# A change to a kernel

A Trainium2 kernel in raw Bass. Each change is traced through the code before it is run; then its result is given, and at the end why.

## The inputs

The reference program's inputs, by name, type and shape:

~~~text
L0_attn_x: float32 [2, 1024, 128]
L0_attn_wq: float32 [1024, 128]
L0_attn_wk: float32 [1024, 128]
L0_attn_wv: float32 [1024, 128]
L0_attn_wo: float32 [128, 1024]
L0_ffn_router_w: float32 [128, 8]
L0_ffn_router_b: float32 [8]
L0_ffn_w1: float32 [8, 128, 256]
L0_ffn_b1: float32 [8, 256]
L0_ffn_w2: float32 [8, 256, 128]
L0_ffn_b2: float32 [8, 128]
L1_attn_qkv: float32 [384, 128]
L1_attn_wo: float32 [128, 128]
L1_ffn_fast_b: float32 [16, 16]
L1_ffn_w_fc: float32 [512, 128]
L1_ffn_w_proj: float32 [128, 512]
L1_ffn_u: float32 [512, 16]
L1_ffn_v: float32 [16, 128]
L1_ffn_gate: float32 []
~~~

## The kernel

This version passes the check below. Parts that the changes do not touch are left out, as marked.

~~~python
from contextlib import ExitStack
import numpy as np
import concourse.bass as bass
from concourse import mybir
F32 = mybir.dt.float32
BF16 = mybir.dt.bfloat16
U32 = mybir.dt.uint32
ALU = mybir.AluOpType
ACT = mybir.ActivationFunctionType
AX = mybir.AxisListType
P = 128
B, S, D = 2, 1024, 128
T = B * S
NT = T // P
ST = S // P
BANK = 512
TPB = BANK // P
NB = T // BANK
HEADS = 16
DH0 = 64
HPC = P // DH0
CH0 = HEADS // HPC
DH1 = D // HEADS
HPG = 4
G1 = HEADS // HPG
E, TOPK, F0 = 8, 2, 256
CAP = -(-T * TOPK * 5 // (E * 4))
FC0 = F0 // P
UNITS = FC0 * NB
F1 = 512
FC1 = F1 // P
RANK = 16
NPROB = 3
TBANKS = 3
PROJ1 = (0, 1, 2, 3, 6, 7)
QUEUED = 4
NMASK = 4
EPS = 1e-5
MASKED = -1e30
F32R = mybir.dt.float32r
PARTS = 3
STACK = PARTS * PARTS * DH1
KIB = 1024
REGION = 156
C_IDENT, C_CAUSAL, C_UPPER, C_IOTA, C_END = 0, 128, 256, 384, 392
def constant_table():
    c = np.zeros((P, C_END), np.float32)
    i = np.arange(P)
    c[:, C_IDENT:C_IDENT + P] = np.eye(P)
    c[:, C_CAUSAL:C_CAUSAL + P] = np.where(i[None, :] > i[:, None], MASKED, 0.0)
    c[:, C_UPPER:C_UPPER + P] = i[:, None] < i[None, :]
    c[:, C_IOTA:C_IOTA + E] = np.arange(E)
    return c
def rotary_table():
    inv = (1.0 / np.float32(10000.0) ** (np.arange(0, DH1, 2, dtype=np.float32) / np.float32(DH1))).astype(np.float32)
    angle = np.arange(S, dtype=np.float32)[None, :] * inv[:, None]
    cos, sin = np.cos(angle), np.sin(angle)
    cos8, sin8 = np.concatenate([cos, cos]), np.concatenate([-sin, sin])
    return np.ascontiguousarray(np.stack([np.tile(cos8, (HEADS, 1)), np.tile(sin8, (HEADS, 1))], 1), np.float32)
class Attention:
    def __init__(self, heads, turns, copies, project):
# ... lines 62 to 67 left out
        self.per = self.n // turns
# ... lines 69 to 77 left out
        self.ahead = len(self.rounds)
        for step in range(self.n + 8):
            if 2 <= step < self.n + 2:
                c, b, qt, h = self.items[step - 2]
                for k0 in range(0, qt + 1, TPB):
                    self.add(step, "T", (step - 2, k0, min(TPB, qt + 1 - k0)), [copies[len(self.rounds) % len(copies)]])
                self.round_of[step - 2] = len(self.rounds) - 1
            if project:
                c, at = divmod(step, self.per)
                for c2, b2, start in ((c, 1, 1), (c + 1, 0, self.per // B + 4)):
                    u, odd = divmod(at - start, 2)
                    if 0 <= u < 6 and not odd and c2 < turns:
                        self.project(step, c2, b2, u)
            self.done_by.append(dict(self.copied))
    def project(self, step, c, b, u):
        self.add(step, "P", (c, b, u // 2, u % 2), ["act"] if u // 2 == 2 else ["act", "dve"])
    def add(self, step, what, args, engines):
        for e in engines:
            self.copied[e] += 1
        self.at_step[step].append(len(self.rounds))
        self.rounds.append((what, args, {e: self.copied[e] for e in engines}))
    def group(self, i):
        return i // self.heads
    def ends_group(self, i):
        return 0 <= i < self.n and self.items[i][3] == self.heads - 1
    def projected(self, c, b, what, j, engine):
        return next(n for w, args, n in self.rounds if w == "P" and args == (c, b, what, j))[engine]
    def projection(self, c, b, what, j):
        return next(r for r, (w, args, _) in enumerate(self.rounds) if w == "P" and args == (c, b, what, j))
def shift(k, qt):
    n = (qt + 1) * P
    return BANK // 2 if k == 0 and BANK < n < BANK + BANK // 2 else 0
def stage_order(k):
    y = {"y moments": 0, "y norm": 1} if k == 2 else {"y moments": 0, "y norm": 0}
    x = {"x moments": 2, "x norm": 3} if k == 2 else {"x norm": 1, "x moments": 0}
    if k == 0 or k == 4:
        steps = x if k == 0 else {"y moments": 0, "y norm": 1}
    else:
        steps = {**y, **x} if k == 2 else {"y moments": 0, "x norm": 1, "y norm": 0, "x moments": 0}
    return [(what, step - lag) for step in range(NB + 3) for what, lag in steps.items() if 0 <= step - lag < NB]
def build(nc, x, w0, wo0, router_w, router_b, w1, b1, w2, b2, wl1, wo1, fast_bT, w_fc, w_proj, uT, v, gate,
          consts, rotary, out):
    with ExitStack() as ctx:
        def sb(name, shape, dt=F32):
            return ctx.enter_context(nc.sbuf_tensor(name, shape, dt))
        def sem(name):
            return ctx.enter_context(nc.semaphore(name))
        region_at = -(-nc.sbuf_base // 64) * 64
        sb("region", [P, (REGION * KIB + region_at - nc.sbuf_base) // 4 + 8])
        def at(kib, name, shape, dt=F32):
            return nc.alloc_sbuf_tensor_at(name, shape, dt, offset=region_at + kib * KIB)
        attnT = at(0, "attnT", [P, B, CH0, S])
        Qs = at(64, "Qs", [P, B, HPC, S], F32R)
        Kh = at(80, "Kh", [P, B, HPC, S], F32R)
        Kl = at(96, "Kl", [P, B, HPC, S], F32R)
        Ql = at(148, "Ql", [P, B, S], F32R)
        V0 = at(112, "V0", [P, B, ST, P])
        PT0 = at(120, "PT0", [P, 2, HPC, S])
        probs = at(136, "probs", [P, NPROB, S])
        yn = at(136, "yn", [P, 2, TPB, D])
        hT = at(0, "hT", [P, 2, FC0, T])
        acc = at(32, "acc", [P, NT, D])
        wgT = at(40, "wgT", [E, T])
        router = at(48, "router", [P, 8, NT, E])
        lg, ex, top, before, wgt, sel0, sel1, keep = (router[:, n, :, :] for n in range(8))
        idx = at(52, "idx", [P, NT, 8], U32)
        selb = at(53, "selb", [P, NT, E], BF16)
        beforeb = at(54, "beforeb", [P, NT, E], BF16)
        attn1T = at(0, "attn1T", [P, B, G1, S])
        V1 = at(32, "V1", [P, NT, P])
        Zb = at(40, "Zb", [P, NMASK, S], BF16)
        Sm = at(48, "Sm", [P, NMASK, S])
        cs = at(56, "cs", [P, 2, S])
        QS = at(64, "QS", [P, B, HPG, S], BF16)
        KS = at(80, "KS", [P, B, HPG, S], BF16)
        rot = at(96, "rot", [P, 8, S])
        PT1 = at(96, "PT1", [P, 2, HPG, S])
        parts = at(136, "parts", [P, 2, PARTS, S], BF16)
        xn = at(148, "xn", [P, NT, D])
        relu = at(0, "relu", [P, FC1, T])
        X = sb("X", [P, NT, D])
        xnT = sb("xnT", [P, T])
        stats = sb("stats", [P, 2, NT, 6])
        mv = sb("mv", [P, 2, NT, 2])
        rstd = sb("rstd", [P, 2, NT])
        power = sb("power", [P, TPB])
        cst = sb("cst", [P, C_END])
        identb = sb("identb", [P, P], BF16)
        causalb = sb("causalb", [P, P], BF16)
        upperb = sb("upperb", [P, P], BF16)
        onesb = sb("onesb", [P, P], BF16)
        onesf = sb("onesf", [1, P])
        ident = cst[:, C_IDENT:C_IDENT + P]
        den0 = sb("den0", [P, 2, HPC, ST])
        rden0 = sb("rden0", [P, HPC, ST])
        factorsT = sb("factorsT", [HPC * ST, P])
        den = sb("den", [P, 4, HPG])
        rden = sb("rden", [P, 2, HPG])
        rdb = sb("rdb", [P, 2, P])
        rs = sb("rs", [P, 2, P])
        nmax = sb("nmax", [P, 4])
        scratch = sb("scratch", [1, 3])
        m1 = sb("m1", [P, NT])
        idxf = sb("idxf", [P, NT, TOPK])
        gsum = sb("gsum", [P, NT])
        wcol = sb("wcol", [P, 2, NT])
        w0s = sb("w0s", [P, 3, P])
        wo0s = sb("wo0s", [P, CH0, D])
        rws = sb("rws", [P, E])
        rbs = sb("rbs", [1, E])
# ... lines 188 to 206 left out
        split = nc.dram_tensor("split", (2, PARTS, D, T), BF16, kind="Internal").ap()
        factors = nc.dram_tensor("factors", (CH0 * B, HPC, S), F32, kind="Internal").ap()
        pS = [ctx.enter_context(nc.psum_tensor(f"pS{i}", [P, 2 * BANK], F32)) for i in range(2)]
        pT = [ctx.enter_context(nc.psum_tensor(f"pT{i}", [P, BANK], F32)) for i in range(TBANKS)]
        pO = ctx.enter_context(nc.psum_tensor("pO", [P, BANK], F32))
# ... lines 212 to 219 left out
        const_ready = sem("const_ready")
        zeros_ready = sem("zeros_ready")
        st = [[sem(f"st_{w}{k}") for k in range(5)] for w in "yx"]
        var = [[sem(f"var_{w}{k}") for k in range(5)] for w in "yx"]
        rst = [[sem(f"rstd_{w}{k}") for k in range(5)] for w in "yx"]
        yn_ready = [sem(f"yn_ready{k}") for k in range(5)]
        x_added = [sem(f"x_added{k}") for k in range(5)]
        xn_ready = [sem(f"xn_ready{k}") for k in range(5)]
        tr_done = [sem(f"tr_done{k}") for k in range(5)]
        xnT_ready = [sem(f"xnT_ready{k}") for k in range(5)]
        y_done = [sem(f"y_done{k}") for k in range(5)]
        dens_inverted, turned, turned_copied, factors_out, factors_in, rescaled = (sem(n) for n in ("dens_inverted", "turned", "turned_copied", "factors_out", "factors_in", "rescaled"))
        names = ["s", "mx", "z", "p", "t", "cp_act", "cp_dve", "rd1", "rd", "o", "rs", "n"]
        A = [{n: sem(f"a{k}_{n}") for n in names} for k in range(2)]
        proj1, proj1_copied = sem("proj1"), sem("proj1_copied")
        pO_cleared = sem("pO_cleared")
        rope, rope_sin, part_a, part_v, part_stored = sem("rope"), sem("rope_sin"), sem("part_a"), sem("part_v"), [sem("part_stored0"), sem("part_stored1")]
        ld_stack = [sem("ld_stack0"), sem("ld_stack1")]
        b1_ready = sem("b1_ready")
        lg_done = sem("lg_done")
        r_ = sem("router_step")
        ex_ready = sem("ex_ready")
# ... lines 242 to 252 left out
        L = [Attention(HPC, CH0, ["act", "dve"], True), Attention(HPG, G1, ["act"], False)]
        block = ctx.enter_context(nc.Block())
        @block.sync
        def _(sp):
            for j in range(NB):
                sp.dma_start(X[:, j * TPB:(j + 1) * TPB, :],
                             x[j * BANK:(j + 1) * BANK, :].rearrange("(n p) d -> p n d", p=P)).then_inc(ld_x, 16)
            sp.dma_start(cst[:, :], consts).then_inc(ld_c, 16)
            sp.dma_start(w0s[:, :, :], w0[0, :, :, :]).then_inc(ld_w0, 16)
            for dst, src in ((wfc[:, :, :], w_fc.rearrange("(c p) d -> p c d", p=P)), (wpj[:, :], w_proj),
                             (wo0s[:, :, :], wo0.rearrange("(c p) d -> p c d", p=P)),
                             (rws[:, :], router_w), (rbs[:, :], router_b),
                             (b1s[:, :, :], b1), (b2s[:, :], b2),
                             (wl1s[:, :, :], wl1), (wo1s[:, :, :], wo1),
                             (fbs[:, :], fast_bT), (uTs[:, :], uT), (vs[:, :], v),
                             (gates[:, :], gate.to_broadcast([RANK, 1]))):
                sp.dma_start(dst, src).then_inc(ld_w, 16)
            for e in range(2):
                sp.dma_start(w1s[:, e, :], w1[e, :, :]).then_inc(ld_w1[e], 16)
                sp.dma_start(w2s[:, e, :, :], w2[e, :, :].rearrange("(c p) d -> p c d", p=P)).then_inc(ld_w2[e], 16)
            plan = L[0]
            def halves(c, b):
                lo, hi = slice(0, DH0), slice(DH0, P)
                sp.wait_ge(A[0]["cp_dve"], plan.projected(c, b, 0, 1, "dve"))
                sp.dma_start(Qs[hi, b, 0, :].bitcast(F32), Ql[lo, b, :].bitcast(F32)).then_inc(ld_half[b], 16)
                sp.dma_start(Qs[lo, b, 1, :].bitcast(F32), Ql[hi, b, :].bitcast(F32)).then_inc(ld_half[b], 16)
                sp.wait_ge(A[0]["cp_dve"], plan.projected(c, b, 1, 1, "dve"))
                for kx in (Kh, Kl):
                    sp.dma_start(kx[hi, b, 0, :].bitcast(F32), kx[lo, b, 0, :].bitcast(F32)).then_inc(ld_half[b], 16)
                    sp.dma_start(kx[lo, b, 1, :].bitcast(F32), kx[hi, b, 1, :].bitcast(F32)).then_inc(ld_half[b], 16)
            def spread(half):
                sp.wait_ge(turned_copied, half + 1)
                sp.dma_start(factors[half, :, :].rearrange("h (t q) -> (h t) q", q=P), factorsT[:, :]).then_inc(factors_out, 16)
                if half == 0:
                    sp.wait_ge(q_p, 5 * (FC1 + 1))
                else:
                    sp.wait_ge(rescaled, half)
                sp.wait_ge(factors_out, 16 * (half + 1))
                for h in range(HPC):
                    sp.dma_start(rsb0[h * DH0:(h + 1) * DH0, :], factors[half, h:h + 1, :].to_broadcast([DH0, S]))\
                        .then_inc(factors_in, 16)
            halves(0, 0)
# ... lines 295 to 313 left out
            def stacks(b, g):
                def heads(w, parts):
                    return split[w, parts, g * (HPG * DH1):(g + 1) * (HPG * DH1), b * S:(b + 1) * S]\
                        .rearrange("k (h d) s -> k d h s", h=HPG)
                for i in range(PARTS):
                    for j in range(PARTS):
                        row = (i * PARTS + j) * DH1
                        sp.dma_start(QS[row:row + DH1, b, :, :], heads(0, slice(i, i + 1)).rearrange("k d h s -> (k d) h s"))\
                            .then_inc(ld_stack[b], 16)
                        sp.dma_start(KS[row:row + DH1, b, :, :], heads(1, slice(j, j + 1)).rearrange("k d h s -> (k d) h s"))\
                            .then_inc(ld_stack[b], 16)
# ... lines 325 to 332 left out
            for g in range(G1 - 1):
                for b in range(B):
                    sp.wait_ge(A[1]["s"], g * L[1].per + (b + 1) * L[1].per // B)
                    stacks(b, g + 1)
            for j in range(NB):
# ... lines 338 to 342 left out
        def _(pool):
            def powers(k):
                for what, j in stage_order(k):
                    if what == "y moments":
                        power_of(k, 0, j)
                    if what == "y norm":
                        t = slice(j * TPB, (j + 1) * TPB)
                        pool.wait_ge(yn_ready[k], j + 1)
                        pool.tensor_tensor(X[:, t, :], X[:, t, :], yn[:, j % 2, :, :], ALU.add).then_inc(x_added[k], 1)
                    if what == "x moments":
                        power_of(k, 1, j)
            def power_of(k, w, j):
                r = rstd[:, w, j * TPB:(j + 1) * TPB]
                pool.wait_ge(var[w][k], j + 1)
                pool.tensor_tensor(r, r, power[:, :], ALU.pow).then_inc(rst[w][k], 1)
            pool.memset(power[:, :], -0.5).then_inc(zeros_ready, 1)
            pool.wait_ge(zeros_ready, 1)
            powers(0)
            pool.memset(onesb[:, :], 1.0).then_inc(zeros_ready, 1)
            pool.memset(onesf[:, :], 1.0).then_inc(zeros_ready, 1)
            steps = [0]
            def link(i):
                steps[0] += 1
                i.then_inc(q_p, 1)
                pool.wait_ge(q_p, steps[0])
            def ternary(w, n, t0, t1):
                scale, up, down = wsc[:, n:n + 1], half_up[:, n:n + 1], half_down[:, n:n + 1]
                pool.tensor_scalar(t0, w, up, None, ALU.is_gt)
                link(pool.tensor_scalar(t1, w, down, None, ALU.is_lt))
                link(pool.tensor_tensor(t0, t0, t1, ALU.subtract))
                link(pool.tensor_tensor(t0, t0, w, ALU.subtract))
                link(pool.tensor_tensor(t0, t0, w, ALU.add))
                link(pool.tensor_scalar(w, t0, scale, None, ALU.mult))
            pool.wait_ge(q_d, 4)
            for f in range(FC1):
                ternary(wfc[:, f, :], f, wq_t[:, 0, 0:D], wq_t[:, 1, 0:D])
            ternary(wpj[:, :], FC1, wq_t[:, 0, :], wq_t[:, 1, :])
            for half in range(CH0 * B):
                values = attnT[:, half % B, half // B, :]
                pool.wait_ge(A[0]["n"], (half + 1) * ST)
                pool.wait_ge(factors_in, 16 * HPC * (half + 1))
                pool.tensor_tensor(values, values, rsb0, ALU.mult).then_inc(rescaled, 1)
            powers(1)
            powers(2)
            pool.wait_ge(ld_rot, 16)
            for i in range(4):
                pool.wait_ge(proj1_copied, 5 * (i // 2 * 2 + 1) + i % 2 * 2 + 2)
                pool.tensor_tensor(rot[:, 2 * i + 1, :], rot[:, 2 * i + 1, :], cs[:, 1, :], ALU.mult).then_inc(rope_sin, 1)
            powers(3)
            powers(4)
        @block.scalar
        def _(act):
            def copies_T(k):
                for j in range(NB):
                    act.wait_ge(tr_done[k], j + 1)
                    nc.scalar.copy(xnT[:, j * BANK:(j + 1) * BANK], bank[4 + j]).then_inc(xnT_ready[k], 1)
            def projected(a, args, p):
                _, b, what, j = args
                cols = slice(j * BANK, (j + 1) * BANK)
                if what == 0:
                    nc.scalar.mul(Qs[0:DH0, b, 0, cols], p[0:DH0, :], DH0 ** -0.5)
                    i = nc.scalar.mul(Qs[DH0:P, b, 1, cols], p[DH0:P, :], DH0 ** -0.5)
                elif what == 1:
                    nc.scalar.copy(Kh[0:DH0, b, 0, cols], p[0:DH0, :])
                    i = nc.scalar.copy(Kh[DH0:P, b, 1, cols], p[DH0:P, :])
                else:
                    i = nc.scalar.copy(V0[:, b, j * TPB:(j + 1) * TPB, :], p)
                i.then_inc(a["cp_act"], 1)
            def factors_out(a, g):
                act.wait_ge(a["o"], g + 1)
                nc.scalar.copy(rs[:, g % 2, :], pO[:, P:2 * P]).then_inc(a["rs"], 1)
            def attention(k):
                a, plan = A[k], L[k]
                PT = PT0 if k == 0 else PT1
                for i in range(plan.n + QUEUED + 1):
                    if k == 1 and plan.ends_group(i - QUEUED):
                        factors_out(a, plan.group(i - QUEUED))
                    for r in plan.at_step[i]:
                        what, args, copies = plan.rounds[r]
                        if "act" not in copies:
                            continue
                        act.wait_ge(a["t"], r + 1)
                        if what == "P":
                            projected(a, args, pT[r % TBANKS][:, :])
                            continue
                        item, k0, nk = args
                        h, g = plan.items[item][3], plan.group(item)
                        if g >= 2:
                            act.wait_ge(a["o"], g - 1)
                        nc.scalar.copy(PT[:, g % 2, h, k0 * P:(k0 + nk) * P], pT[r % TBANKS][:, 0:nk * P])\
                            .then_inc(a["cp_act"], 1)
                    if i < plan.n:
                        _, b, qt, h = plan.items[i]
                        n, g = (qt + 1) * P, plan.group(i)
                        if i >= NPROB:
                            act.wait_ge(a["t"], plan.round_of[i - NPROB] + 1)
                        half, at_half = divmod(i, plan.per // B)
                        if k == 0:
                            total = den0[:, half % 2, h, qt:qt + 1]
                            if half >= 2 and at_half == 0:
                                act.wait_ge(dens_inverted, half - 1)
                        else:
                            total = den[:, g % 4, h:h + 1]
                            if g >= 4 and h == 0:
                                act.wait_ge(a["rd1"], g - 3)
                        act.wait_ge(a["mx"], i + 1)
                        src, sign = (pS[i % 2][:, shift(k, qt):], 1.0) if k == 0 else (Sm[:, i % NMASK, :], -1.0)
                        nc.scalar.activation(probs[:, i % NPROB, 0:n], src[:, 0:n], ACT.Exp,
                                             bias=nmax[:, i % 4:i % 4 + 1], scale=sign,
                                             accum_out=total).then_inc(a["p"], 1)
            copies_T(0)
            for r in range(L[0].ahead):
                act.wait_ge(A[0]["t"], r + 1)
                projected(A[0], L[0].rounds[r][1], pT[r % TBANKS][:, :])
            attention(0)
            act.wait_ge(lowA_done, 1)
            nc.scalar.activation(lowA[:, :], bank[4][0:RANK, 0:D], ACT.Copy, scale=gates[:, 0:1]).then_inc(lowA_ready, 1)
            act.wait_ge(w1e_done, 1)
            nc.scalar.copy(w1e[:, :], bank[5]).then_inc(we_ready, 1)
            act.wait_ge(w2e_done, 1)
# ... lines 463 to 466 left out
            def gelus(e, buf):
                act.wait_ge(b1_ready, e + 1)
                for u in range(UNITS):
                    f, j = u % FC0, u // FC0
                    act.wait_ge(up_done, e * UNITS + u + 1)
                    nc.scalar.activation(hT[:, buf, f, j * BANK:(j + 1) * BANK], bank[u % 4], ACT.Gelu,
                                         bias=b1e[:, buf, f:f + 1]).then_inc(h_ready, 1)
            gelus(0, 0)
            for j in range(NB):
                act.wait_ge(wgT_done, j + 1)
                nc.scalar.copy(wgT[:, j * BANK:(j + 1) * BANK], bank[4 + j][0:E, :]).then_inc(wgT_ready, 1)
            with act.Fori(0, E // 2 - 1) as t:
                gelus(t * 2 + 1, 1)
                gelus(t * 2 + 2, 0)
            gelus(E - 1, 1)
            def part(i, j):
                if j == 0 and i >= 2:
                    act.wait_ge(part_stored[i % 2], 16)
                if j == 0:
                    act.wait_ge(rope, 2 * i + 2)
                else:
                    act.wait_ge(part_v, 2 * i + 1)
                nc.scalar.copy(parts[:, i % 2, j, :], rot[:, 2 * i, :]).then_inc(part_a, 1)
            for j in range(-1, NB):
                if j < NB - 1:
                    act.wait_ge(tr_done[2], j + 2)
                    nc.scalar.copy(xnT[:, (j + 1) * BANK:(j + 2) * BANK], bank[4 + (j + 1) % 2]).then_inc(xnT_ready[2], 1)
                if j < 0:
                    continue
# ... lines 496 to 516 left out
            for j in range(NB):
                act.wait_ge(tr_done[3], j + 1)
                nc.scalar.copy(xnT[:, j * BANK:(j + 1) * BANK], bank[4 + j % 2]).then_inc(xnT_ready[3], 1)
                for f in range(FC1 + 1):
                    if f < FC1:
                        u = j * FC1 + f
                        act.wait_ge(fc_done, u + 1)
                        nc.scalar.activation(relu[:, f, j * BANK:(j + 1) * BANK], bank[6 + f % 2], ACT.Relu).then_inc(relu_ready, 1)
                    if f >= 1:
                        r = relu[:, f - 1, j * BANK:(j + 1) * BANK]
# ... lines 527 to 529 left out
        def _(dve):
            def moments(k, w, j, tile):
                for n in range(j * TPB, (j + 1) * TPB):
                    i = nc.vector.bn_stats(stats[:, w, n, :], tile(n))
                i.then_inc(st[w][k], 1)
                dve.wait_ge(st[w][k], 2 * j + 1)
                for n in range(j * TPB, (j + 1) * TPB):
                    i = nc.vector.bn_aggr(mv[:, w, n, :], stats[:, w, n, :])
                i.then_inc(st[w][k], 1)
                dve.wait_ge(st[w][k], 2 * j + 2)
                nc.vector.tensor_scalar_add(rstd[:, w, j * TPB:(j + 1) * TPB], mv[:, w, j * TPB:(j + 1) * TPB, 1], EPS)\
                    .then_inc(var[w][k], 1)
            def norm(k, w, j, tile, to, done):
                dve.wait_ge(rst[w][k], j + 1)
                for n in range(j * TPB, (j + 1) * TPB):
                    i = nc.vector.tensor_scalar(to(n), tile(n), mv[:, w, n, 0:1], rstd[:, w, n:n + 1],
                                                ALU.subtract, ALU.mult)
                i.then_inc(done, 1)
# ... lines 548 to 564 left out
            def y_tile(n):
                return bank[n // TPB][:, (n % TPB) * P:(n % TPB + 1) * P]
            def projected(a, args, p):
                _, b, what, j = args
                cols = slice(j * BANK, (j + 1) * BANK)
                if what == 0:
                    nc.vector.scalar_tensor_tensor(Ql[0:DH0, b, cols], p[0:DH0, :], DH0 ** -0.5,
                                                   Qs[0:DH0, b, 0, cols].bitcast(F32), ALU.mult, ALU.subtract)
                    i = nc.vector.scalar_tensor_tensor(Ql[DH0:P, b, cols], p[DH0:P, :], DH0 ** -0.5,
                                                       Qs[DH0:P, b, 1, cols].bitcast(F32), ALU.mult, ALU.subtract)
                else:
                    nc.vector.tensor_tensor(Kl[0:DH0, b, 0, cols], p[0:DH0, :], Kh[0:DH0, b, 0, cols].bitcast(F32), ALU.subtract)
                    i = nc.vector.tensor_tensor(Kl[DH0:P, b, 1, cols], p[DH0:P, :], Kh[DH0:P, b, 1, cols].bitcast(F32), ALU.subtract)
                i.then_inc(a["cp_dve"], 1)
            def copy_turned(half):
                dve.wait_ge(turned, half + 1)
                if half >= 1:
                    dve.wait_ge(factors_out, 16 * half)
                nc.vector.tensor_copy(factorsT[:, :], pO[0:HPC * ST, P:2 * P]).then_inc(turned_copied, 1)
            def attention(k, put):
                a, plan = A[k], L[k]
                PT = PT0 if k == 0 else PT1
                def outputs(g):
                    if k == 0:
                        dve.wait_ge(a["o"], g + 1)
                        if g % ST == 0 and g > 0:
                            copy_turned(g // ST - 1)
                        nc.vector.tensor_copy(put(*plan.order[g]), pO[:, 0:P]).then_inc(a["n"], 1)
                    else:
                        dve.wait_ge(a["rs"], g + 1)
                        nc.vector.tensor_tensor(put(*plan.order[g]), pO[:, 0:P], rs[:, g % 2, :], ALU.mult).then_inc(a["n"], 1)
                def invert(half):
                    dve.wait_ge(a["p"], (half + 1) * (plan.per // B))
                    if half >= 1:
                        dve.wait_ge(turned, half)
                    nc.vector.reciprocal(rden0[:, :, :], den0[:, half % 2, :, :]).then_inc(dens_inverted, 1)
                def reciprocals(g):
                    dve.wait_ge(a["p"], (g + 1) * plan.heads)
                    nc.vector.reciprocal(rden[:, g % 2, 0:plan.heads], den[:, g % 4, 0:plan.heads]).then_inc(a["rd1"], 1)
                def spread(g):
                    dve.wait_ge(a["rd1"], g + 1)
                    if g >= 2:
                        dve.wait_ge(a["o"], g - 1)
                    nc.vector.tensor_copy(
                        rdb[:, g % 2, :].rearrange("p (h w) -> p h w", h=plan.heads),
                        rden[:, g % 2, 0:plan.heads].rearrange("p (h o) -> p h o", o=1).to_broadcast([P, plan.heads, P // plan.heads]))\
                        .then_inc(a["rd"], 1)
                def mask(i):
                    n = (plan.items[i][2] + 1) * P
                    dve.wait_ge(a["s"], i + 1)
                    if i >= NMASK:
                        dve.wait_ge(a["p"], i - NMASK + 1)
                    nc.vector.tensor_scalar(Zb[:, i % NMASK, 0:n], pS[i % 2][:, 0:n], 0.0, MASKED,
                                            ALU.is_equal, ALU.mult).then_inc(a["z"], 1)
# ... lines 619 to 632 left out
                for i in range(plan.n + QUEUED + 2):
# ... lines 634 to 637 left out
                    if finished:
                        outputs(plan.group(i - QUEUED - 1))
                    if summed:
                        reciprocals(plan.group(i - 2))
                    if k == 0 and i >= 2 and (i - 1) % (plan.per // B) == 0:
                        invert(i // (plan.per // B) - 1)
                    if i < plan.n:
                        maximum(i)
                    if summed:
                        spread(plan.group(i - 2))
                    for r in plan.at_step[i]:
                        what, args, copies = plan.rounds[r]
                        if "dve" not in copies:
                            continue
                        if what == "P":
                            dve.wait_ge(a["cp_act"], copies["act"])
                            projected(a, args, pT[r % TBANKS][:, :])
                            continue
                        item, k0, nk = args
                        hh, gg = plan.items[item][3], plan.group(item)
                        dve.wait_ge(a["t"], r + 1)
                        if gg >= 2:
                            dve.wait_ge(a["o"], gg - 1)
                        nc.vector.tensor_copy(PT[:, gg % 2, hh, k0 * P:(k0 + nk) * P], pT[r % TBANKS][:, 0:nk * P])\
                            .then_inc(a["cp_dve"], 1)
            dve.wait_ge(ld_c, 16)
            nc.vector.tensor_copy(identb[:, :], ident)
            nc.vector.tensor_copy(causalb[:, :], cst[:, C_CAUSAL:C_CAUSAL + P])
            nc.vector.tensor_copy(upperb[:, :], cst[:, C_UPPER:C_UPPER + P]).then_inc(const_ready, 1)
            norm_stage(0, None, None)
            for r, (what, args, copies) in enumerate(L[0].rounds[:L[0].ahead]):
                if "dve" in copies:
                    dve.wait_ge(A[0]["cp_act"], copies["act"])
                    projected(A[0], args, pT[r % TBANKS][:, :])
            dve.wait_ge(ld_w, 16 * 13)
            nc.vector.tensor_reduce(wsc[:, 0:FC1], wfc[:, :, :], AX.X, ALU.add, apply_absolute_value=True)
            nc.vector.tensor_reduce(wsc[:, FC1:FC1 + 1], wpj[:, :], AX.X, ALU.add, apply_absolute_value=True).then_inc(q_d, 1)
            dve.wait_ge(q_d, 1)
            nc.vector.tensor_scalar(wsc[:, 0:FC1], wsc[:, 0:FC1], 1.0 / D, 1e-5, ALU.mult, ALU.max)
# ... lines 677 to 682 left out
            def y_ready(k):
                return lambda j: dve.wait_ge(y_done[k], j + 1)
            dve.wait_ge(ld_half[0], CH0 * (16 * 6))
            dve.wait_ge(ld_half[1], CH0 * (16 * 6))
            norm_stage(1, y_tile, y_ready(1))
            nc.vector.tensor_copy(b1e[:, 0, :], b1s[:, 0, :]).then_inc(b1_ready, 1)
# ... lines 689 to 693 left out
            nc.vector.tensor_tensor(lg, logits,
                                    m1[:, :].rearrange("p (n o) -> p n o", o=1).to_broadcast([P, NT, E]),
                                    ALU.subtract).then_inc(r_, 1)
            dve.wait_ge(ex_ready, 1)
            for n in range(NT):
# ... lines 699 to 711 left out
            dve.wait_ge(r_, 6)
            nc.vector.tensor_tensor(sel0, sel0, sel1, ALU.add).then_inc(r_, 1)
            dve.wait_ge(r_, 7)
            nc.vector.tensor_copy(selb[:, :, :], sel0)
            nc.vector.tensor_tensor(wgt, sel0, ex, ALU.mult)
            nc.vector.memset(before[:, 0, :], 0.0).then_inc(r_, 1)
            for n in range(1, NT):
                dve.wait_ge(r_, 7 + n)
                nc.vector.tensor_tensor(before[:, n, :], before[:, n - 1, :], sel0[:, n - 1, :], ALU.add).then_inc(r_, 1)
            dve.wait_ge(r_, 7 + NT)
            nc.vector.tensor_copy(beforeb[:, :, :], before).then_inc(r_, 1)
            nc.vector.tensor_reduce(gsum[:, :], wgt, AX.X, ALU.add).then_inc(r_, 1)
            dve.wait_ge(r_, 9 + NT)
            nc.vector.reciprocal(gsum[:, :], gsum[:, :]).then_inc(r_, 1)
# ... lines 726 to 738 left out
            def weighted_sums(t, more):
# ... lines 740 to 744 left out
                for e in range(2):
# ... lines 746 to 751 left out
                    for n in range(NT):
                        if n % TPB == 0:
                            dve.wait_ge(down_done, (t * 2 + e) * NB + n // TPB + 1)
                        nc.vector.scalar_tensor_tensor(acc[:, n, :], bank[4 + n // TPB][:, (n % TPB) * P:(n % TPB + 1) * P],
                                                       wcol[:, e, n:n + 1], acc[:, n, :], ALU.mult, ALU.add).then_inc(added, 1)
            with dve.Fori(0, E // 2 - 1) as t:
                weighted_sums(t, True)
# ... lines 759 to 761 left out
            def left(i, j):
                to = rot[:, 2 * i, :] if j == 0 else parts[:, i % 2, 2, :]
                dve.wait_ge(part_a, 2 * i + j + 1)
                nc.vector.tensor_tensor(to, rot[:, 2 * i, :], parts[:, i % 2, j, :], ALU.subtract).then_inc(part_v, 1)
            for i in range(5):
                if i < 4:
# ... lines 768 to 771 left out
                if i < 4:
                    dve.wait_ge(rope, 2 * i + 1)
                    dve.wait_ge(rope_sin, i + 1)
                    nc.vector.tensor_tensor(rot[:, 2 * i, :], rot[:, 2 * i, :], rot[:, 2 * i + 1, :], ALU.add).then_inc(rope, 1)
                if i >= 1:
                    left(i - 1, 1)
# ... lines 778 to 783 left out
        def _(pe):
            def transposes(k):
                for n in range(NT):
                    if n % TPB == 0:
                        pe.wait_ge(xn_ready[k], n // TPB + 1)
                    i = nc.tensor.transpose(bank[4 + n // TPB][:, (n % TPB) * P:(n % TPB + 1) * P], xn[:, n, :], ident)
                    if n % TPB == TPB - 1:
                        i.then_inc(tr_done[k], 1)
            def project(args, p):
                _, b, what, j = args
                if what < 2:
                    return nc.tensor.matmul(p, w0s[:, what, :], xnT[:, b * S + j * BANK:b * S + (j + 1) * BANK],
                                            start=True, stop=True)
                for t in range(TPB):
                    col = b * S + j * BANK + t * P
                    m = nc.tensor.matmul(p[:, t * P:(t + 1) * P], xnT[:, col:col + P], w0s[:, 2, :],
                                         start=True, stop=True)
                return m
            def turn(half):
                pe.wait_ge(dens_inverted, half + 1)
                if half >= 1:
                    pe.wait_ge(turned_copied, half)
                nc.tensor.transpose(pO[0:HPC * ST, P:2 * P], rden0[:, :, :].rearrange("p h t -> p (h t)"), ident)\
                    .then_inc(turned, 1)
            def values(k, g, i):
                a, plan = A[k], L[k]
                w = P // plan.heads
                PT = PT0 if k == 0 else PT1
# ... lines 812 to 819 left out
                for e2, done in plan.done_by[i - QUEUED + 2].items():
                    if done:
                        pe.wait_ge(a["cp_" + e2], done)
                for kt in range(qt + 1):
                    for h in range(plan.heads):
                        if k == 0:
                            v, rows = V0[:, b, kt, h * w:(h + 1) * w], slice(h * w, (h + 1) * w)
                        else:
                            head = c * HPG + h
                            v, rows = V1[:, b * ST + kt, head * DH1:(head + 1) * DH1], slice(h * w, h * w + DH1)
                        m = nc.tensor.matmul(pO[rows, 0:P], v, PT[:, g % 2, h, kt * P:(kt + 1) * P],
                                             start=(kt == 0), stop=(kt == qt), skip_group_check=True)
                m.then_inc(a["o"], 1)
            def attention(k):
                a, plan = A[k], L[k]
                for i in range(plan.n + QUEUED + 1):
                    if i < plan.n:
                        c, b, qt, h = plan.items[i]
                        q = slice(qt * P, (qt + 1) * P)
                        if i >= 2:
                            pe.wait_ge(a["p"] if k == 0 else a["mx"], i - 1)
                        if k == 0 and i % (plan.per // B) == 0:
                            for e2 in ("act", "dve"):
                                pe.wait_ge(a["cp_" + e2], plan.projected(c, b, 1, 1, e2))
                            pe.wait_ge(ld_half[b], (c + 1) * (16 * 6))
                        if k == 1 and i % (plan.per // B) == 0:
                            pe.wait_ge(ld_stack[b], (c + 1) * (16 * 2 * PARTS * PARTS))
                        off = shift(k, qt) // P
                        split_at = TPB - off
                        for c0, c1 in ((0, min(qt + 1, split_at)), (split_at, qt + 1)):
                            if c0 >= c1:
                                continue
                            last = c1 == qt + 1
                            if k == 0:
                                c1 = max(c1, 2)
                                lhs, rhs = Qs[:, b, h, q], (Kh, Kl)
                            else:
                                lhs, rhs = QS[0:STACK, b, h, q], (KS[0:STACK],)
                            for n, keys in enumerate(rhs):
                                nc.tensor.matmul(pS[i % 2][:, (off + c0) * P:(off + c1) * P], lhs,
                                                 keys[:, b, h, c0 * P:c1 * P], start=(n == 0),
                                                 stop=(n == len(rhs) - 1 and not last))
                        nc.tensor.matmul(pS[i % 2][:, (off + qt) * P:(off + qt + 1) * P], identb[:, :], causalb[:, :],
                                         start=False, stop=True).then_inc(a["s"], 1)
                    if plan.ends_group(i - QUEUED):
                        values(k, plan.group(i - QUEUED), i)
                    if i < plan.n + 2:
                        if i >= 2:
                            pe.wait_ge(a["p"], i - 1)
                        for r in plan.at_step[i]:
                            what, args, copies = plan.rounds[r]
                            if r >= TBANKS:
                                for e2, c2 in plan.rounds[r - TBANKS][2].items():
                                    pe.wait_ge(a["cp_" + e2], c2)
                            if what == "P":
                                if args[1:] == (0, 0, 0):
                                    pe.wait_ge(ld_w0, args[0] * 16 + 16)
                                m = project(args, pT[r % TBANKS][:, :])
                            else:
                                item, k0, nk = args
                                for kt in range(nk):
                                    m = nc.tensor.transpose(pT[r % TBANKS][:, kt * P:(kt + 1) * P],
                                                            probs[:, item % NPROB, (k0 + kt) * P:(k0 + kt + 1) * P], ident)
                            m.then_inc(a["t"], 1)
# ... lines 884 to 887 left out
            for r in range(L[0].ahead):
                if r >= TBANKS:
                    for e2, c2 in L[0].rounds[r - TBANKS][2].items():
                        pe.wait_ge(A[0]["cp_" + e2], c2)
                project(L[0].rounds[r][1], pT[r % TBANKS][:, :]).then_inc(A[0]["t"], 1)
            attention(0)
            pe.wait_ge(A[0]["n"], len(L[0].order))
            turn(CH0 * B - 1)
            pe.wait_ge(rescaled, CH0 * B - 1)
            pe.wait_ge(ld_w, 16 * 13)
            for n in range(NT):
                if n == ST:
                    pe.wait_ge(rescaled, CH0 * B)
                for c in range(CH0):
                    m = nc.tensor.matmul(bank[n // TPB][:, (n % TPB) * P:(n % TPB + 1) * P],
# ... lines 903 to 906 left out
            for e2 in ("act", "dve"):
                pe.wait_ge(A[0]["cp_" + e2], L[0].copied[e2])
            nc.tensor.matmul(bank[4][0:RANK, 0:D], fbs[:, :], vs[:, :], start=True, stop=True).then_inc(lowA_done, 1)
            pe.wait_ge(q_p, 5 * (FC1 + 1))
# ... lines 911 to 919 left out
            transposes(1)
            pe.wait_ge(zeros_ready, 3)
            pe.wait_ge(xnT_ready[1], NB)
            for n in range(NT):
# ... lines 924 to 927 left out
            def up(e, buf, first=False):
                pe.wait_ge(ld_w1[buf], (e - buf) * 8 + 16)
                for u in range(UNITS):
                    f, j = u % FC0, u // FC0
                    if not first or u >= 4:
                        pe.wait_ge(h_ready, e * UNITS + u - 3)
                    nc.tensor.matmul(bank[u % 4], w1s[:, buf, f * P:(f + 1) * P], xnT[:, j * BANK:(j + 1) * BANK],
                                     start=True, stop=True).then_inc(up_done, 1)
# ... lines 936 to 1030 left out
def kernel(L0_attn_x, L0_attn_wq, L0_attn_wk, L0_attn_wv, L0_attn_wo, L0_ffn_router_w, L0_ffn_router_b, L0_ffn_w1,
# ... lines 1032 to 1052 left out
    args = [nc.dram_tensor(f"in_{n}", a.shape, mybir.dt.from_np(a.dtype), kind="ExternalInput").ap() for n, a in arrays.items()]
    out = nc.dram_tensor("out", (T, D), F32, kind="ExternalOutput").ap()
# ... lines 1055 to 1058 left out
~~~

## The check

Each version is built for the chip and then run in the instruction-level simulator with its race detector on. The run must end, and the outputs must be finite and agree with the reference within bounds. A version can fail by a data race, a semaphore race, a deadlock, NaN or inf, wrong values, a read of memory that it has not written, or a refusal by the build. The simulator fills memory that was never written with NaN and refuses most reads of bytes that still belong to an earlier tile. The race detector takes semaphore waits and drains, with what follows from them, as order. Queue order serves between TensorE's matmuls and transposes, except in the row-tile case below; on another engine it does not order a compute instruction's write after an earlier compute instruction's read, whatever the distance. It also counts as data races, when nothing orders them, two engines on one PSUM bank and 32-partition quadrant, reads included; two matmuls from different row tiles of one tiling mode into one bank and quadrant; and two Pool instructions in which different Q7 cores both read or both write the same 16 partitions, the cores being counted from each operand's start partition. A wait on an engine's compute instruction covers its earlier compute instructions. Most reads of SBUF or PSUM bytes last written under another tensor's name are refused, padding included.

## Change 1, to the kernel above

~~~diff
--- before.py
+++ after.py
@@ -41,7 +41,7 @@
 PARTS = 3
 STACK = PARTS * PARTS * DH1
 KIB = 1024
-REGION = 156
+REGION = 160
 C_IDENT, C_CAUSAL, C_UPPER, C_IOTA, C_END = 0, 128, 256, 384, 392
 def constant_table():
     c = np.zeros((P, C_END), np.float32)
@@ -84,13 +84,13 @@
                 self.round_of[step - 2] = len(self.rounds) - 1
             if project:
                 c, at = divmod(step, self.per)
-                for c2, b2, start in ((c, 1, 1), (c + 1, 0, self.per // B + 4)):
+                for c2, b2, start in ((c, 1, 1), (c + 1, 0, self.per // B + 1)):
                     u, odd = divmod(at - start, 2)
                     if 0 <= u < 6 and not odd and c2 < turns:
                         self.project(step, c2, b2, u)
             self.done_by.append(dict(self.copied))
     def project(self, step, c, b, u):
-        self.add(step, "P", (c, b, u // 2, u % 2), ["act"] if u // 2 == 2 else ["act", "dve"])
+        self.add(step, "P", (c, b, u // 2, u % 2), ["act", "dve"] if (c, b) == (0, 0) and u // 2 < 2 else ["act"])
     def add(self, step, what, args, engines):
         for e in engines:
             self.copied[e] += 1
@@ -100,6 +100,8 @@
         return i // self.heads
     def ends_group(self, i):
         return 0 <= i < self.n and self.items[i][3] == self.heads - 1
+    def split_number(self, c, b, what, j):
+        return ((c * B + b) - 1) * 4 + what * 2 + j
     def projected(self, c, b, what, j, engine):
         return next(n for w, args, n in self.rounds if w == "P" and args == (c, b, what, j))[engine]
     def projection(self, c, b, what, j):
@@ -133,6 +135,7 @@
         Ql = at(148, "Ql", [P, B, S], F32R)
         V0 = at(112, "V0", [P, B, ST, P])
         PT0 = at(120, "PT0", [P, 2, HPC, S])
+        raw = at(156, "raw", [P, 2, BANK])
         probs = at(136, "probs", [P, NPROB, S])
         yn = at(136, "yn", [P, 2, TPB, D])
         hT = at(0, "hT", [P, 2, FC0, T])
@@ -153,6 +156,8 @@
         rot = at(96, "rot", [P, 8, S])
         PT1 = at(96, "PT1", [P, 2, HPG, S])
         parts = at(136, "parts", [P, 2, PARTS, S], BF16)
+        rdb = at(128, "rdb", [P, 2, P])
+        rs = at(129, "rs", [P, 2, P])
         xn = at(148, "xn", [P, NT, D])
         relu = at(0, "relu", [P, FC1, T])
         X = sb("X", [P, NT, D])
@@ -173,8 +178,6 @@
         factorsT = sb("factorsT", [HPC * ST, P])
         den = sb("den", [P, 4, HPG])
         rden = sb("rden", [P, 2, HPG])
-        rdb = sb("rdb", [P, 2, P])
-        rs = sb("rs", [P, 2, P])
         nmax = sb("nmax", [P, 4])
         scratch = sb("scratch", [1, 3])
         m1 = sb("m1", [P, NT])
@@ -229,6 +232,7 @@
         xnT_ready = [sem(f"xnT_ready{k}") for k in range(5)]
         y_done = [sem(f"y_done{k}") for k in range(5)]
         dens_inverted, turned, turned_copied, factors_out, factors_in, rescaled = (sem(n) for n in ("dens_inverted", "turned", "turned_copied", "factors_out", "factors_in", "rescaled"))
+        high_done, split_done = sem("high_done"), sem("split_done")
         names = ["s", "mx", "z", "p", "t", "cp_act", "cp_dve", "rd1", "rd", "o", "rs", "n"]
         A = [{n: sem(f"a{k}_{n}") for n in names} for k in range(2)]
         proj1, proj1_copied = sem("proj1"), sem("proj1_copied")
@@ -273,10 +277,16 @@
             plan = L[0]
             def halves(c, b):
                 lo, hi = slice(0, DH0), slice(DH0, P)
-                sp.wait_ge(A[0]["cp_dve"], plan.projected(c, b, 0, 1, "dve"))
+                if (c, b) == (0, 0):
+                    sp.wait_ge(A[0]["cp_dve"], plan.projected(c, b, 0, 1, "dve"))
+                else:
+                    sp.wait_ge(split_done, plan.split_number(c, b, 0, 1) + 1)
                 sp.dma_start(Qs[hi, b, 0, :].bitcast(F32), Ql[lo, b, :].bitcast(F32)).then_inc(ld_half[b], 16)
                 sp.dma_start(Qs[lo, b, 1, :].bitcast(F32), Ql[hi, b, :].bitcast(F32)).then_inc(ld_half[b], 16)
-                sp.wait_ge(A[0]["cp_dve"], plan.projected(c, b, 1, 1, "dve"))
+                if (c, b) == (0, 0):
+                    sp.wait_ge(A[0]["cp_dve"], plan.projected(c, b, 1, 1, "dve"))
+                else:
+                    sp.wait_ge(split_done, plan.split_number(c, b, 1, 1) + 1)
                 for kx in (Kh, Kl):
                     sp.dma_start(kx[hi, b, 0, :].bitcast(F32), kx[lo, b, 0, :].bitcast(F32)).then_inc(ld_half[b], 16)
                     sp.dma_start(kx[lo, b, 1, :].bitcast(F32), kx[hi, b, 1, :].bitcast(F32)).then_inc(ld_half[b], 16)
@@ -373,11 +383,35 @@
                 link(pool.tensor_tensor(t0, t0, w, ALU.subtract))
                 link(pool.tensor_tensor(t0, t0, w, ALU.add))
                 link(pool.tensor_scalar(w, t0, scale, None, ALU.mult))
+            plan = L[0]
+            def split_projection(c, b):
+                for what in range(2):
+                    for j in range(2):
+                        number = plan.split_number(c, b, what, j)
+                        cols = slice(j * BANK, (j + 1) * BANK)
+                        source = raw[:, number % 2, :]
+                        rows = (slice(0, DH0), slice(DH0, P))
+                        high = [(Qs, Kh)[what][rows[h], b, h, cols] for h in range(HPC)]
+                        low = [Ql[rows[h], b, cols] if what == 0 else Kl[rows[h], b, h, cols] for h in range(HPC)]
+                        pool.wait_ge(A[0]["cp_act"], plan.projected(c, b, what, j, "act"))
+                        for h in range(HPC):
+                            i = pool.tensor_copy(high[h], source[rows[h], :])
+                        i.then_inc(high_done, 1)
+                        pool.wait_ge(high_done, number + 1)
+                        for h in range(HPC):
+                            i = pool.tensor_tensor(low[h], source[rows[h], :], high[h].bitcast(F32), ALU.subtract)
+                        i.then_inc(split_done, 1)
+            split_projection(0, 1)
             pool.wait_ge(q_d, 4)
             for f in range(FC1):
                 ternary(wfc[:, f, :], f, wq_t[:, 0, 0:D], wq_t[:, 1, 0:D])
             ternary(wpj[:, :], FC1, wq_t[:, 0, :], wq_t[:, 1, :])
             for half in range(CH0 * B):
+                c, b = divmod(half, B)
+                if b == 0 and c + 1 < CH0:
+                    split_projection(c + 1, 0)
+                elif b == 1 and c + 1 < CH0:
+                    split_projection(c + 1, 1)
                 values = attnT[:, half % B, half // B, :]
                 pool.wait_ge(A[0]["n"], (half + 1) * ST)
                 pool.wait_ge(factors_in, 16 * HPC * (half + 1))
@@ -397,9 +431,14 @@
                     act.wait_ge(tr_done[k], j + 1)
                     nc.scalar.copy(xnT[:, j * BANK:(j + 1) * BANK], bank[4 + j]).then_inc(xnT_ready[k], 1)
             def projected(a, args, p):
-                _, b, what, j = args
+                c, b, what, j = args
                 cols = slice(j * BANK, (j + 1) * BANK)
-                if what == 0:
+                if (c, b) != (0, 0) and what < 2:
+                    number = L[0].split_number(c, b, what, j)
+                    if number >= 2:
+                        act.wait_ge(split_done, number - 1)
+                    i = nc.scalar.mul(raw[:, number % 2, :], p, DH0 ** -0.5 if what == 0 else 1.0)
+                elif what == 0:
                     nc.scalar.mul(Qs[0:DH0, b, 0, cols], p[0:DH0, :], DH0 ** -0.5)
                     i = nc.scalar.mul(Qs[DH0:P, b, 1, cols], p[DH0:P, :], DH0 ** -0.5)
                 elif what == 1:
@@ -414,9 +453,7 @@
             def attention(k):
                 a, plan = A[k], L[k]
                 PT = PT0 if k == 0 else PT1
-                for i in range(plan.n + QUEUED + 1):
-                    if k == 1 and plan.ends_group(i - QUEUED):
-                        factors_out(a, plan.group(i - QUEUED))
+                def rounds_out(i):
                     for r in plan.at_step[i]:
                         what, args, copies = plan.rounds[r]
                         if "act" not in copies:
@@ -431,6 +468,7 @@
                             act.wait_ge(a["o"], g - 1)
                         nc.scalar.copy(PT[:, g % 2, h, k0 * P:(k0 + nk) * P], pT[r % TBANKS][:, 0:nk * P])\
                             .then_inc(a["cp_act"], 1)
+                def exponential(i):
                     if i < plan.n:
                         _, b, qt, h = plan.items[i]
                         n, g = (qt + 1) * P, plan.group(i)
@@ -450,6 +488,15 @@
                         nc.scalar.activation(probs[:, i % NPROB, 0:n], src[:, 0:n], ACT.Exp,
                                              bias=nmax[:, i % 4:i % 4 + 1], scale=sign,
                                              accum_out=total).then_inc(a["p"], 1)
+                for i in range(plan.n + QUEUED + 1):
+                    if k == 1 and plan.ends_group(i - QUEUED):
+                        factors_out(a, plan.group(i - QUEUED))
+                    if k == 0:
+                        exponential(i)
+                        rounds_out(i)
+                    else:
+                        rounds_out(i)
+                        exponential(i)
             copies_T(0)
             for r in range(L[0].ahead):
                 act.wait_ge(A[0]["t"], r + 1)
@@ -649,10 +696,6 @@
                         what, args, copies = plan.rounds[r]
                         if "dve" not in copies:
                             continue
-                        if what == "P":
-                            dve.wait_ge(a["cp_act"], copies["act"])
-                            projected(a, args, pT[r % TBANKS][:, :])
-                            continue
                         item, k0, nk = args
                         hh, gg = plan.items[item][3], plan.group(item)
                         dve.wait_ge(a["t"], r + 1)
@@ -839,8 +882,11 @@
                         if i >= 2:
                             pe.wait_ge(a["p"] if k == 0 else a["mx"], i - 1)
                         if k == 0 and i % (plan.per // B) == 0:
-                            for e2 in ("act", "dve"):
-                                pe.wait_ge(a["cp_" + e2], plan.projected(c, b, 1, 1, e2))
+                            if i == 0:
+                                for e2 in ("act", "dve"):
+                                    pe.wait_ge(a["cp_" + e2], plan.projected(c, b, 1, 1, e2))
+                            else:
+                                pe.wait_ge(split_done, plan.split_number(c, b, 1, 1) + 1)
                             pe.wait_ge(ld_half[b], (c + 1) * (16 * 6))
                         if k == 1 and i % (plan.per // B) == 0:
                             pe.wait_ge(ld_stack[b], (c + 1) * (16 * 2 * PARTS * PARTS))
~~~

### Trace

1. Hunks in order.
- `REGION` 156 → 160: region grows 4 KiB.
- `start` for `(c + 1, 0)`: `per // B + 4` → `+ 1`; `project` lists `dve` only for `(0, 0)`, Q and K.
- `split_number`: new index.
- `raw` at 156 KiB, `[P, 2, BANK]` fp32.
- `rdb` at 128 KiB, `rs` at 129 KiB, no longer `sb` tensors.
- Semaphores `high_done`, `split_done`.
- SP `halves`: waits on `split_done` except for `(0, 0)`.
- Pool `split_projection`: reads `raw`, writes `Qs`, `Kh`, `Ql`, `Kl`; called before `ternary` and in the rescale loop.
- ACT `projected`: `pT` → `raw`.
- ACT `attention`: for `k == 0`, `exponential(i)` precedes `rounds_out(i)`.
- DVE: `"P"` branch removed, with its `cp_act` wait.
- PE: waits on `split_done` at each half start after `i == 0`.

2. Layout. `raw` is 2·512·4 = 4096 B, 156 to 160 KiB, directly after `Ql` (148 to 156). `rdb` and `rs` are 2·128·4 = 1024 B each, 128 to 130. `PT1` and `rot` span 96 to 128 and `parts` starts at 136, so no printed layer-1 tensor overlaps them. They reuse `PT0` bytes (120 to 136). `spread(g)` writes `rdb[:, g % 2]` whole, and `factors_out` writes `rs[:, g % 2]` whole before `outputs` reads it behind `a["rs"]`. Net growth is 2 KiB; lines 188 to 206 are left out, so the total cannot be formed.

3. Numbering. `CH0 = 8`, `ST = 8`, `HPC = 2`, `B = 2` give 256 items, `per = 32`, a half of 16. `split_number(0,1,·)` is 0 to 3, `(1,0)` 4 to 7, `(1,1)` 8 to 11, `(7,1)` 56 to 59. Pool calls `(0,1)`, then `(1,0)` at half 0, `(1,1)` at half 1, up to `(7,1)` at half 13. Each number adds one to `high_done` and one to `split_done`, so `number + 1` matches the call order.

4. Can ACT overwrite a `raw` slot in use? Number 2 writes slot 0 after `act.wait_ge(split_done, 1)`, the end of number 0's subtracts; number 59 waits for 58, the end of number 57 in slot 1. Pool reads after `pool.wait_ge(A[0]["cp_act"], plan.projected(c, b, what, j, "act"))`. Both directions are ordered. The subtract reads `high` behind `pool.wait_ge(high_done, number + 1)`. All Pool operands are SBUF. Whether a Pool write to a float32r tile is accepted and rounds, the Trainium skill does not say.

5. Earlier start. `(c+1, 0)` projections fall at steps 17, 19, 21, 23 (Q, K) and 25, 27 (V) of turn `c`. The last score matmul on `b = 0` is at step 15, the last `values` on `V0[:, 0]` at step 15 + `QUEUED` = 19. ACT waits `a["t"] >= r + 1` on the projection matmul, which covers those earlier matmuls; Pool follows through `cp_act`. The previous `halves` DMAs were waited by PE at step 0 of the turn through `ld_half[b]`. The overwrites are covered.

6. Removed DVE block. It carried only the `cp_act` wait. The `(0, 0)` rounds still go through the `rounds[:ahead]` loop. PE's reuse of `pT[r % 3]` waits on the engines listed for round `r - 3`, now ACT alone for projection rounds other than `(0, 0)` Q and K, where it is the only reader.

7. Does the ACT reorder form a cycle? `exponential(i)` waits for `t` of `round_of[i - 3]`, a step `i - 1` round; a step has at most two T rounds and one P round, so that round needs copies of earlier steps only. It also waits `mx >= i + 1`, which follows score `i`, issued by PE before its step `i` rounds. At step 16 PE waits `split_done >= 4`, fed by ACT steps 1 to 7. At step 32 it waits for 8, fed by steps 17 to 23; Pool reaches `split_projection(1, 0)` after `ternary`, whose `q_d` comes from DVE before its attention loop. `split_projection(1, 1)` follows rescale 0, which needs `n >= 8` and `factors_in`, reached near step 22. The order of `halves` and `spread` on SP (lines 295 to 313) and `maximum` are left out; the printed waits form no cycle.

8. Pool neighbours of the new instructions. For `h = 1` every operand starts at partition 64: `high[1] = Qs[64:128, 1, 1, cols]`, `source[64:128, :]`. Counted from the start partition, as the check counts, core 0 serves partitions 64 to 79, core 3 serves 112 to 127. The unchanged Pool instructions start at partition 0, where core 4 serves 64 to 79. The two `h` instructions touch disjoint partitions, and successive `h = 1` instructions use the same cores, so the function is consistent inside itself.

9. What precedes the first call? `pool.memset(onesb[:, :], 1.0).then_inc(zeros_ready, 1)` writes all 128 partitions, core 4 writing 64 to 79. The first `h = 1` copy writes 64 to 79 from core 0. Pool's only wait between them is on `cp_act`. Does `cp_act` follow the memset? The printed waits on `zeros_ready` are Pool's `>= 1`, before this memset, and `pe.wait_ge(zeros_ready, 3)`, after `attention(0)`. Neither lies on the path to ACT's step 1 copy. The `pow` instructions are covered through `rst` and `norm`, but the memset comes after them. `high_done` is waited only after the `h = 1` copy. The Trainium skill, GPSIMD Engine Reference, warns that consecutive Pool instructions are no barrier between Q7 cores and that a semaphore wait is needed. Two different cores write the same 16 partitions with no order, which the check counts as a data race.

10. What follows it? Number 3's `h = 1` subtract increments `split_done`, which Pool never waits on. Next come `pool.wait_ge(q_d, 4)`, raised by DVE independently of `split_done`, and `pool.tensor_scalar(t0, w, up, None, ALU.is_gt)` on `wfc[:, 0, :]`. If `wfc` spans 128 partitions, as `p=P` in its load indicates, core 4 reads 64 to 79 against core 0's read in the subtract: a second unordered pair.

11. Later trips. `pool.tensor_tensor(values, values, rsb0, ALU.mult)` covers 128 partitions and increments `rescaled`, which Pool does not wait on. At half 1 the copy of number 8 follows rescale 0 with only the `cp_act` wait; ACT's step 33 copy has no printed dependence on `rescaled`. The pair recurs in each turn.

12. Weighing. Byte-level hand-offs on `raw`, `Qs`, `Kh`, `Ql`, `Kl`, `V0` close in steps 4 and 5, and no cycle appears in step 7. The fault met first is step 9, missing order on every schedule, at the first `split_projection(0, 1)`; steps 10 and 11 repeat it later. The byte ranges in those pairs differ, so the finding rests on the check's rule being stated per 16 partitions. A build refusal over space or the float32r Pool output is possible but unsupported by printed lines. The forecast is a data race between Pool cores.

Verdict before the run: it fails with a data race (chance of passing: 24 in 100).

### Result

The version failed with a data race.

~~~text
RaceCondition: Serialization hazard (Pool instruction with Q7 core 4 writing SBUF partitions 64-79 then Pool instruction with Q7 core 0 writing SBUF partitions 64-79): the earlier instruction is Pool instruction #11 and engine Pool is only synchronized with Pool instructions through #10 when the current instruction issues; two Q7 cores both reading, or both writing, the same 16 SBUF partitions at the same time can corrupt data and hang the Pool engine (seen on trn2 hardware). Make the Pool engine wait for the earlier instruction's completion before it issues the current one.
Earlier instruction:
I-574 :  PL Memset out=[dt.bfloat16@onesb_set:[[128, 128], [1, 128]]] mode=Const constant=16256  update:S[zeros_ready]++1
Current instruction:
I-578 :  PL TensorCopy out=[dt.float32r@Qs_50_set+265216:[[4096, 64], [1, 512]]] in=[dt.float32@raw_56_set+65536:[[1024, 64], [1, 512]]]  update:S[high_done]++1
~~~

## Trying a fix

Step 9 found this fault: instruction #11, I-574, is the `onesb` memset, where core 4 writes partitions 64-79; I-578 is the `h = 1` copy into `Qs`, where core 0 does. Pool needs its own completion waits there, and at steps 10 and 11's boundaries after each split and rescale.

~~~diff
--- before.py
+++ after.py
@@ -402,4 +402,6 @@
                             i = pool.tensor_tensor(low[h], source[rows[h], :], high[h].bitcast(F32), ALU.subtract)
                         i.then_inc(split_done, 1)
+                pool.wait_ge(split_done, plan.split_number(c, b, 1, 1) + 1)
+            pool.wait_ge(zeros_ready, 3)
             split_projection(0, 1)
             pool.wait_ge(q_d, 4)
@@ -417,4 +419,5 @@
                 pool.wait_ge(factors_in, 16 * HPC * (half + 1))
                 pool.tensor_tensor(values, values, rsb0, ALU.mult).then_inc(rescaled, 1)
+                pool.wait_ge(rescaled, half + 1)
             powers(1)
             powers(2)
~~~

Every change between full-partition Pool instructions and those starting at partition 64 now has a completion wait; `link` already covers `ternary`. The counts are 3, `split_number(c, b, 1, 1) + 1` and `half + 1`, each raised by earlier Pool instructions, so no cycle is added. What could still fail lies beyond this fault: the unprinted SP order of `halves` and `spread`, or the rounding of Pool's float32r output. A pass is more likely than not. Chance of passing: 77 in 100.

The patched version passed the check.

The run confirms that the three waits together clear the reported pair and leave no other fault that the check finds; it was not made on a chip. No hunk was tested alone, and the order of `halves` and `spread` on SP is left out, so it is not shown that every wait after a split or a rescale is needed. The patch cures the fault and keeps the split on Pool. It gives up overlap between Q7 cores at these boundaries. The waits after the last three rescales, halves 13 to 15, are more than needed, since no split follows them.

## Why change 1 failed

The rule is in the check's terms: two Pool instructions may not both read, or both write, the same 16 partitions from different Q7 cores without order, the cores being counted from each operand's start partition. Byte overlap is not required. Before the change, the Pool instructions printed around this place likely all started at partition 0 (some declarations are left out), so each group of 16 partitions kept its core and no such wait was needed.

The trace in hindsight. Step 9 decided it. Step 10 rested on the left-out `wfc` declaration, and step 7 on the left-out SP order and `maximum`. The run stopped before any pair of steps 10 and 11 was reported. The patched version orders both places: the wait after each split's last subtract closes step 10, and the wait after each rescale closes step 11.

The build accepted the space and the float32r Pool output. The patched version's outputs agree with the reference within bounds in the simulator.

To carry over. When a change brings together Pool instructions whose operands start at different partitions, count the Q7 cores from each start partition for every two of them that no wait orders, adjacent or not, memsets of unrelated tensors included. Wherever the same 16 partitions fall to different cores, both reading or both writing, find a Pool wait that covers the earlier instruction's completion, or an explicit Pool drain between the two.
